# A change to a kernel

A Trainium2 kernel in Tile for eight cores. Each change is traced through the code before it is run; then its result is given, and at the end why.

## The inputs

From the reference program:

~~~python
kernel_name = 'mk_sandwich_d1_jaxref_r4_185ccd'
_drawn_inputs = setup_float32
def setup_float32(seed: int=0):
    np.random.seed(seed)
    _w = jnp.asarray
    def _L0_attn_setup():
        import jax, jax.numpy as jnp
        import numpy as np
        EMBED = 1024
        HEADS = 16
        HEAD_DIM = EMBED // HEADS
        ROT = 64
        B, S = (1, 512)
        MASK_VAL = -1000000000.0
        def _rotate_every_two(x):
            r = jnp.stack((x[..., 1::2], x[..., ::2]), axis=-1)
            return r.reshape(x.shape)
        def _fixed_pos_embedding(seq_len, rot_dim):
            inv_freq = 1.0 / 10000.0 ** (jnp.arange(0, rot_dim, 2, dtype=jnp.float32) / rot_dim)
            t = jnp.arange(seq_len, dtype=jnp.float32)
            sinusoid = jnp.einsum('i,j->ij', t, inv_freq)
            return (jnp.sin(sinusoid), jnp.cos(sinusoid))
        def _apply_rotary(x, sin, cos):
            sin = jnp.repeat(sin[None, :, None, :], 2, axis=3)
            cos = jnp.repeat(cos[None, :, None, :], 2, axis=3)
            return x * cos + _rotate_every_two(x) * sin
        key = jax.random.key(0)
        ks = jax.random.split(key, 5)
        sc = 0.02
        return {'hidden_states': jax.random.normal(ks[0], (B, S, EMBED), jnp.float32), 'Wq': jax.random.normal(ks[1], (EMBED, EMBED), jnp.float32) * sc, 'Wk': jax.random.normal(ks[2], (EMBED, EMBED), jnp.float32) * sc, 'Wv': jax.random.normal(ks[3], (EMBED, EMBED), jnp.float32) * sc, 'Wo': jax.random.normal(ks[4], (EMBED, EMBED), jnp.float32) * sc}
    _L0_attn_in = _L0_attn_setup()
    def _L0_ffn_setup():
        import jax, jax.numpy as jnp
        import numpy as np
        ALPHA = 32
        R = 16
        SCALING = ALPHA / R
        key = jax.random.key(0)
        k1, k2, k3, k4 = jax.random.split(key, 4)
        B_, S, D = (4, 512, 1024)
        H, r, O = (8, R, 1024)
        x = jax.random.normal(k1, (B_, S, D), dtype=jnp.float32)
        A = jax.random.normal(k2, (H, r, D), dtype=jnp.float32) * 0.02
        Bm = jax.random.normal(k3, (H, O, r), dtype=jnp.float32) * 0.02
        Wr = jax.random.normal(k4, (H, D), dtype=jnp.float32) * 0.02
        br = jnp.zeros((H,), dtype=jnp.float32)
        return {'x': x, 'A': A, 'B': Bm, 'Wr': Wr, 'br': br}
    _L0_ffn_in = _L0_ffn_setup()
    _d = {'L0_attn_hidden_states': _L0_attn_in['hidden_states'], 'L0_attn_Wq': _L0_attn_in['Wq'], 'L0_attn_Wk': _L0_attn_in['Wk'], 'L0_attn_Wv': _L0_attn_in['Wv'], 'L0_attn_Wo': _L0_attn_in['Wo'], 'L0_ffn_A': _L0_ffn_in['A'], 'L0_ffn_B': _L0_ffn_in['B'], 'L0_ffn_Wr': _L0_ffn_in['Wr'], 'L0_ffn_br': _L0_ffn_in['br']}
    _x0 = _d['L0_attn_hidden_states']
    _d['L0_attn_hidden_states'] = jax.random.normal(jax.random.fold_in(jax.random.key(0), 1), (4, 512, 1024), dtype=_x0.dtype)
    del _x0
    return _d
def setup_float32(seed=0):
    import zlib
    import numpy as np
    out = dict(_drawn_inputs(seed))
    spreads = {'L0_ffn_br': (0.0, 0.1)}
    factors = {}
    for name, (base, spread) in spreads.items():
        noise = np.random.default_rng([zlib.crc32(name.encode()), seed]).standard_normal(out[name].shape)
        drawn = base * np.exp(spread * noise) if base else spread * noise
        out[name] = jnp.asarray(drawn.astype(out[name].dtype))
    for name, factor in factors.items():
        out[name] = (out[name] * factor).astype(out[name].dtype)
    return out
def setup_inputs():
    return {k: jnp.asarray(v).astype(jnp.bfloat16) for k, v in setup_float32(0).items()}
~~~

## The kernel

This version passes the check below.

~~~python
import numpy as np
import ml_dtypes
from concourse import bass, mybir
from concourse.libnrt import (
    PhysicalAddress,
    get_dma_mask_from_physical,
    logical_to_physical_core_id,
)
ACT = mybir.ActivationFunctionType
OP = mybir.AluOpType
AX = mybir.AxisListType
ET = mybir.EngineType
BF = mybir.dt.bfloat16
F32 = mybir.dt.float32
EPS = 1e-5
NEG = -1.0e30
def input_shard_spec():
    return {
        "L0_attn_hidden_states": (("core_a", "core_b"), None, None),
        "L0_attn_Wq": (None, "hbm"),
        "L0_attn_Wk": (None, "hbm"),
        "L0_attn_Wv": (None, "hbm"),
    }
def _rope_table():
    inv = (1.0 / 10000.0 ** (np.arange(0, 64, 2, dtype=np.float32) / 64)).astype(np.float32)
    ang = np.arange(512, dtype=np.float32)[:, None] * inv[None, :]
    s, c = np.sin(ang), np.cos(ang)
    tab = np.zeros((128, 512), np.float32)
    for p in range(128):
        i = (p % 64) // 2
        tab[p] = (c[:, i] + s[:, i]) if p % 2 == 0 else (c[:, i] - s[:, i])
    return 0.25 * tab
def _consts():
    eye = np.eye(128, dtype=np.float32)
    basis = np.zeros((128, 128), np.float32)
    for i in range(0, 128, 2):
        basis[i, i] = basis[i, i + 1] = basis[i + 1, i] = 1.0
        basis[i + 1, i + 1] = -1.0
    r = np.arange(64)
    half = np.where(r[None, :] <= r[:, None], 0.0, NEG)
    lhs0, lhs1 = np.zeros((64, 128)), np.zeros((64, 128))
    lhs0[r, r] = 1.0
    lhs1[r[:63], 64 + r[:63]] = 1.0
    lhs1[63, 0:64] = 1.0
    rhs1 = half.copy()
    rhs1[63] = NEG
    low = np.tile(np.concatenate([lhs0, lhs1, half, rhs1], axis=1), (2, 1))
    return np.concatenate([eye, basis, low], axis=1).astype(ml_dtypes.bfloat16)
def _perm():
    eye = np.eye(128, dtype=np.float32)
    return np.concatenate([eye, np.roll(eye, 64, axis=1)], axis=0).astype(ml_dtypes.bfloat16)
def _pair():
    q = np.arange(128)
    return np.where(q[:, None] % 64 == q[None, :] % 64, 0.5, 0.0).astype(np.float32)
def _route(arm, rank):
    ph = logical_to_physical_core_id(arm.logical - arm.logical % 8 + rank, arm.node_id_4)
    return dict(
        pid=PhysicalAddress.from_phys(ph).pnc,
        routing_id=arm.pa.rid,
        dma_engine_mask=get_dma_mask_from_physical(arm.pa.phys, ph),
    )
def _engines(arm, src, dst):
    base = arm.logical - arm.logical % 8
    ps = logical_to_physical_core_id(base + src, arm.node_id_4)
    pd = logical_to_physical_core_id(base + dst, arm.node_id_4)
    return bin(get_dma_mask_from_physical(ps, pd)).count("1")
def kernel(tc, ins, outs):
    nc = tc.nc
    out = outs[0].ap().flatten_outer_dims()
    consts_d = nc.inline_tensor(_consts())
    rope_d = nc.inline_tensor(_rope_table())
    perm_d = nc.inline_tensor(_perm())
    pair_d = nc.inline_tensor(_pair())
    drams = dict(consts=consts_d, rope=rope_d, perm=perm_d, pair=pair_d)
    with (
        tc.sbuf_pool(name="w", bufs=1) as w,
        tc.sbuf_pool(name="wk", bufs=2) as wk,
        tc.sbuf_pool(name="sm", bufs=4) as sm,
        tc.psum_pool(name="ps", bufs=1) as ps,
    ):
        arecv = [w.tile([128, 4, 64], BF, name=f"arecv{t}") for t in range(4)]
        recv = [w.tile([128, 8, 512], BF, name=f"recv{t}") for t in range(4)]
        with tc.collective(
            replica_groups=[list(range(8))],
            shared_outs=[t[:] for t in arecv + recv],
            sems=8,
        ) as cc:
            _Kernel(tc, nc, ins, out, drams, w, wk, sm, ps, arecv, recv, cc).run()
class _Kernel:
    def __init__(self, tc, nc, ins, out, drams, w, wk, sm, ps, arecv, recv, cc):
        self.tc, self.nc, self.ins, self.out, self.d = tc, nc, ins, out, drams
        self.w, self.wk, self.sm, self.ps = w, wk, sm, ps
        self.arecv, self.recv, self.cc = arecv, recv, cc
    def load(self):
        nc, w, ins = self.nc, self.w, self.ins
        x = ins["L0_attn_hidden_states"]
        pid = nc.sync.partition_id()
        h = pid % 2
        self.xt = xt = w.tile([128, 4, 1024], BF, name="xt")
        self.cst = cst = w.tile([128, 5, 128], BF, name="cst")
        self.wv = w.tile([128, 8, 512], BF, name="wv")
        self.wkk = w.tile([128, 8, 512], BF, name="wkk")
        self.wq = w.tile([128, 8, 512], BF, name="wq")
        self.wo = w.tile([128, 8, 1024], BF, name="wo")
        self.rope = w.tile([128, 512], F32, name="rope")
        self.perm = w.tile([128, 128], BF, name="perm")
        self.pair = w.tile([128, 128], F32, name="pair")
        self.xo = w.tile([128, 4, 512], BF, name="xo")
        self.bn = w.tile([128, 8, 128], BF, name="bn")
        self.an = w.tile([128, 1024], BF, name="an")
        self.wrn = w.tile([8, 1024], BF, name="wrn")
        self.brb = w.tile([128, 8], BF, name="brb")
        nc.scalar.preload_act_table_set("natural_log_exp_and_others")
        for t in range(2):
            nc.sync.dma_start(out=xt[:, t, :], in_=x[0, t * 128:(t + 1) * 128, :])
        nc.scalar.dma_start(out=cst[:], in_=self.d["consts"][:, :].rearrange("p (a c) -> p a c", a=5))
        v = ins["L0_attn_Wv"][:, :].rearrange("(k p) c -> p k c", p=128)
        for g in range(2):
            nc.sync.dma_start(out=self.wv[:, g * 4:(g + 1) * 4, :], in_=v[:, g * 4:(g + 1) * 4, :])
        for t in range(2, 4):
            nc.sync.dma_start(out=xt[:, t, :], in_=x[0, t * 128:(t + 1) * 128, :])
        for g in range(2):
            for tile, name in ((self.wkk, "L0_attn_Wk"), (self.wq, "L0_attn_Wq")):
                v = ins[name][:, :].rearrange("(k p) c -> p k c", p=128)
                nc.sync.dma_start(out=tile[:, :, g * 256:(g + 1) * 256], in_=v[:, :, g * 256:(g + 1) * 256])
            if g == 0:
                nc.sync.dma_start(out=self.rope[:], in_=self.d["rope"][:, :])
        nc.sync.dma_start(out=self.perm[:], in_=self.d["perm"][bass.ds(h * 128, 128), :])
        wod = ins["L0_attn_Wo"]
        for g in range(2):
            row = h * 512 if g == 0 else 512 - h * 512
            nc.sync.dma_start(
                out=self.wo[:, g * 4:(g + 1) * 4, :],
                in_=wod[bass.ds(row, 512), :].rearrange("(k p) c -> p k c", p=128),
            )
        nc.sync.dma_start(out=self.pair[:], in_=self.d["pair"][:, :])
        for t in range(4):
            for g in range(2):
                nc.sync.dma_start(out=self.xo[g * 64:(g + 1) * 64, t, :],
                                  in_=x[0, bass.ds(h * 64 + t * 128, 64), g * 512:(g + 1) * 512])
        nc.sync.dma_start(out=self.an[:], in_=ins["L0_ffn_A"][:, :, :].rearrange("h r d -> (h r) d"))
        nc.sync.dma_start(out=self.wrn[:], in_=ins["L0_ffn_Wr"][:, :])
        nc.sync.dma_start(out=self.bn[:], in_=ins["L0_ffn_B"][:, :, :].rearrange("h (p i) r -> p h (i r)", p=128))
        nc.sync.dma_start(out=self.brb[:], in_=ins["L0_ffn_br"][:].unsqueeze(0).to_broadcast([128, 8]))
        self.ident, self.basis = cst[:, 0, :], cst[:, 1, :]
        self.eps = w.tile([128, 1], F32, name="eps")
        nc.gpsimd.memset(self.eps[:], EPS)
        self.leps = w.tile([128, 1], F32, name="leps")
        nc.gpsimd.memset(self.leps[:], float(np.log(EPS / 256.0)))
        self.vt = w.tile([128, 4, 512], BF, name="vt")
        self.xnT = w.tile([128, 8, 512], BF, name="xnT")
        self.kqT = w.tile([128, 4, 2, 512], BF, name="kqT")
    def mm(self, shape, name="mm"):
        return self.ps.tile(shape, F32, name="mm", bufs=2)
    def tr(self, shape):
        return self.ps.tile(shape, BF, name="tr")
    def rsqrt(self, v, scale, bias):
        nc = self.nc
        lg = self.sm.tile([128, 1], F32, name="lg")
        nc.scalar.activation(lg[:], v, ACT.Ln, bias=bias, scale=scale)
        rs = self.sm.tile([128, 1], F32, name="rs")
        nc.scalar.activation(rs[:], lg[:], ACT.Exp, scale=-0.5)
        return rs[:], lg[:]
    def ln_x(self, t):
        nc, sm, xt = self.nc, self.sm, self.xt
        st = sm.tile([128, 2, 6], F32, name="st")
        for g in range(2):
            nc.vector.bn_stats(st[:, g, :], xt[:, t, g * 512:(g + 1) * 512])
        mv = sm.tile([128, 2], F32, name="mv")
        nc.vector.bn_aggr(mv[:], st[:])
        r, _ = self.rsqrt(mv[:, 1:2], 1.0, self.eps[:])
        xn = self.wk.tile([128, 1024], BF, name="xn")
        nc.vector.tensor_scalar(xn[:], xt[:, t, :], mv[:, 0:1], r, op0=OP.subtract, op1=OP.mult)
        tr = self.tr([128, 8, 128])
        for c in range(8):
            nc.tensor.transpose(tr[:, c, :], xn[:, c * 128:(c + 1) * 128], self.ident)
        nc.vector.tensor_copy(self.xnT[:, :, t * 128:(t + 1) * 128], tr[:])
    def vproj(self, t):
        nc = self.nc
        p = self.mm([128, 512])
        for c in range(8):
            nc.tensor.matmul(p[:], self.xnT[:, c, t * 128:(t + 1) * 128], self.wv[:, c, :], start=c == 0, stop=c == 7)
        nc.scalar.copy(self.vt[:, t, :], p[:])
    def kq_mm(self, j, u):
        nc = self.nc
        p = self.mm([128, 2, 256])
        for i, wt in enumerate((self.wkk, self.wq)):
            for c in range(8):
                nc.tensor.matmul(p[:, i, :], wt[:, c, j * 128:(j + 1) * 128], self.xnT[:, c, u * 256:(u + 1) * 256],
                                 start=c == 0, stop=c == 7)
        raw = self.wk.tile([128, 2, 256], BF, name="kqraw")
        nc.scalar.copy(raw[:], p[:])
        self.kqp[j, u] = p, raw
    def kq_rot(self, j, u):
        nc = self.nc
        p, raw = self.kqp.pop((j, u))
        nc.tensor.matmul(p[:].rearrange("p a b -> p (a b)"), self.basis, raw[:].rearrange("p a b -> p (a b)"),
                         start=True, stop=True)
        nc.vector.tensor_tensor(self.kqT[:, j, :, u * 256:(u + 1) * 256], p[:],
                                self.rope[:, u * 256:(u + 1) * 256].unsqueeze(1).to_broadcast([128, 2, 256]),
                                op=OP.mult)
    def scores(self, t, j):
        nc, kqT = self.nc, self.kqT
        if j == 0:
            self.ssum[t] = self.w.tile([128, 8], F32, name=f"ssum{t}")
        nk = 128 * (t + 1)
        s = self.ps.tile([128, 2, 512], F32, name="s", bufs=2)
        for e in range(2):
            r = slice(64 * e, 64 * e + 64)
            nc.tensor.matmul(s[:, e, 0:nk], kqT[r, j, 1, t * 128:(t + 1) * 128], kqT[r, j, 0, 0:nk],
                             start=True, stop=False, skip_group_check=True)
        for half in range(2):
            for e in range(2):
                r = slice(64 * e, 64 * e + 64)
                c0 = nk - 128 + 64 * half
                nc.tensor.matmul(s[:, e, c0:c0 + 64], self.cst[r, 2 + half, :],
                                 self.cst[r, 4, half * 64:(half + 1) * 64], start=False, stop=True,
                                 skip_group_check=True)
        nm = self.sm.tile([128, 2], F32, name="nm")
        nc.vector.tensor_reduce(nm[:], s[:, :, 0:nk], axis=AX.X, op=OP.max, negate=True)
        p = self.wk.tile([128, 2, 512], BF, name="p", bufs=3)
        for e in range(2):
            nc.scalar.activation(p[:, e, 0:nk], s[:, e, 0:nk], ACT.Exp, bias=nm[:, e:e + 1],
                                 accum_out=self.ssum[t][:, 2 * j + e:2 * j + e + 1])
        self.probs[t, j] = p
    def flip(self, t, j):
        nc = self.nc
        p = self.probs.pop((t, j))
        tr = self.tr([128, 2, 4, 128])
        for e in range(2):
            for k in range(t + 1):
                nc.tensor.transpose(tr[:, e, k, :], p[:, e, k * 128:(k + 1) * 128], self.ident)
        pT = self.wk.tile([128, 2, 4, 128], BF, name="pT", bufs=3)
        if t > 1 and j % 2:
            nc.scalar.copy(pT[:, :, 0:t + 1, :], tr[:, :, 0:t + 1, :])
        else:
            nc.vector.tensor_copy(pT[:, :, 0:t + 1, :], tr[:, :, 0:t + 1, :])
        self.flips[t, j] = pT
    def values(self, t, j):
        nc = self.nc
        if j == 0:
            self.av = self.ps.tile([128, 8, 64], F32, name="av")
        pT = self.flips.pop((t, j))
        for e in range(2):
            hd = 2 * j + e
            for k in range(t + 1):
                nc.tensor.matmul(self.av[:, hd, :], pT[:, e, k, :], self.vt[:, k, hd * 64:(hd + 1) * 64],
                                 start=k == 0, stop=k == t, skip_group_check=True)
    def attn_close(self, t):
        nc, w = self.nc, self.w
        rec = self.sm.tile([128, 8, 1], F32, name="rec")
        nc.vector.reciprocal(rec[:, :, 0], self.ssum[t][:])
        otok = self.wk.tile([128, 8, 64], BF, name="otok")
        nc.vector.tensor_tensor(otok[:], self.av[:], rec[:].to_broadcast([128, 8, 64]), op=OP.mult)
        ot = otok[:].rearrange("p h d -> p (h d)")
        p = self.mm([128, 4, 128])
        for c in range(4):
            nc.tensor.matmul(p[:, c, :], ot[:, c * 128:(c + 1) * 128], self.perm[:], start=True, stop=True,
                             skip_group_check=True)
        asend = w.tile([128, 4, 64], BF, name=f"asend{t}")
        aown = w.tile([128, 4, 64], BF, name=f"aown{t}")
        nc.vector.tensor_copy(asend[:], p[:, :, 64:128])
        nc.scalar.copy(aown[:], p[:, :, 0:64])
        return asend, aown
    def wo_center(self):
        nc, w = self.nc, self.w
        sums = w.tile([128, 8], F32, name="wosum")
        nm = w.tile([128, 8], F32, name="womean")
        for g in range(2):
            c4 = slice(4 * g, 4 * g + 4)
            for c in range(4 * g, 4 * g + 4):
                junk = self.wk.tile([128, 1024], BF, name="junk")
                nc.scalar.activation(junk[:], self.wo[:, c, :], ACT.Copy, accum_out=sums[:, c:c + 1])
            nc.vector.tensor_scalar(nm[:, c4], sums[:, c4], 1.0 / 1024.0, None, op0=OP.mult)
            for c in range(4 * g, 4 * g + 4):
                nc.vector.tensor_scalar(self.wo[:, c, :], self.wo[:, c, :], nm[:, c:c + 1], None, op0=OP.subtract)
    def prepare(self):
        nc, w = self.nc, self.w
        mv = w.tile([128, 4, 2], F32, name="xomv")
        for t in range(4):
            st = self.sm.tile([128, 1, 6], F32, name="sto")
            nc.vector.bn_stats(st[:, 0, :], self.xo[:, t, :])
            nc.vector.bn_aggr(mv[:, t, :], st[:])
        self.aw = aw = w.tile([128, 8, 136], BF, name="aw")
        self.bm = bm = w.tile([128, 1024], BF, name="bm")
        mus = []
        for n, src in ((128, self.an), (8, self.wrn)):
            sm_ = w.tile([n, 1], F32, name=f"asum{n}")
            junk = self.wk.tile([128, 1024], BF, name="junk")
            nc.scalar.activation(junk[0:n, :], src[:], ACT.Copy, accum_out=sm_[:])
            mu = w.tile([n, 1], F32, name=f"amu{n}")
            nc.vector.tensor_scalar(mu[:], sm_[:], 1.0 / 1024.0, None, op0=OP.mult)
            nc.vector.tensor_scalar(src[:], src[:], mu[:], None, op0=OP.subtract)
        bp = w.tile([128, 8, 8, 16], BF, name="bp")
        nc.gpsimd.tensor_copy(bp[:], self.bn[:].rearrange("p h (i r) -> p i h r", i=8))
        yield
        for n, src, col in ((128, self.an, 0), (8, self.wrn, 128)):
            tr = self.tr([128, 8, n])
            for c in range(8):
                nc.tensor.transpose(tr[:, c, :], src[:, c * 128:(c + 1) * 128], self.ident[0:n, 0:n])
            nc.vector.tensor_copy(aw[:, :, col:col + n], tr[:])
            yield
        p = self.mm([128, 8])
        nc.tensor.matmul(p[:], self.pair[:], mv[:].rearrange("p a b -> p (a b)"), start=True, stop=True)
        self.nmx = w.tile([128, 8], F32, name="nmx")
        nc.vector.tensor_scalar(self.nmx[:], p[:], -1.0, None, op0=OP.mult)
        tr = self.tr([128, 8, 128])
        for i in range(8):
            nc.tensor.transpose(tr[:, i, :], bp[:, i, :, :].rearrange("p h r -> p (h r)"), self.ident)
        bsum = w.tile([128, 1], F32, name="bsum")
        braw = w.tile([128, 8, 128], BF, name="braw")
        nc.scalar.activation(braw[:], tr[:], ACT.Copy, accum_out=bsum[:])
        bmu = w.tile([128, 1], F32, name="bmu")
        nc.vector.tensor_scalar(bmu[:], bsum[:], 1.0 / 1024.0, None, op0=OP.mult)
        nc.vector.tensor_scalar(bm[:].rearrange("q (p i) -> q i p", i=8), braw[:], bmu[:], None, op0=OP.subtract)
        yield
        yield
        tr = self.tr([128, 8, 128])
        for c in range(8):
            nc.tensor.transpose(tr[:, c, :], bm[:, c * 128:(c + 1) * 128], self.ident)
        bT = w.tile([128, 8, 128], BF, name="bT")
        nc.vector.tensor_copy(bT[:], tr[:])
        yield
        g = self.mm([128, 128])
        for c in range(8):
            nc.tensor.matmul(g[:], bT[:, c, :], bT[:, c, :], start=c == 0, stop=c == 7)
        self.gram = w.tile([128, 2, 128], BF, name="gram")
        nc.vector.tensor_copy(self.gram[:, 0, :], g[:])
        nc.vector.tensor_tensor(self.gram[:, 1, :], g[:], self.gram[:, 0, :], op=OP.subtract)
    def sumsq(self, src, bias):
        nc = self.nc
        sq = self.sm.tile([128, 1], F32, name="sq")
        junk = self.wk.tile([128, 512], BF, name="junk2")
        nc.scalar.activation(junk[:], src, ACT.Square, bias=bias, accum_out=sq[:])
        p = self.mm([128, 1])
        nc.tensor.matmul(p[:], self.pair[:], sq[:], start=True, stop=True)
        return p
    def post(self, t, aown):
        nc, sm, wk = self.nc, self.sm, self.wk
        y = self.mm([128, 512])
        for c in range(8):
            src = aown if c < 4 else self.arecv[t]
            for g in range(2):
                nc.tensor.matmul(y[g * 64:(g + 1) * 64, :], src[:, c % 4, :], self.wo[:, c, g * 512:(g + 1) * 512],
                                 start=c == 0, stop=c == 7, skip_group_check=True)
        yield
        v1 = self.sumsq(y[:], 0.0)
        r1, _ = self.rsqrt(v1[:], 1.0 / 512.0, self.eps[:])
        yield
        x1 = wk.tile([128, 512], BF, name="x1")
        nc.vector.scalar_tensor_tensor(x1[:], y[:], r1, self.xo[:, t, :], op0=OP.mult, op1=OP.add)
        tr = self.tr([128, 4, 128])
        for c in range(4):
            nc.tensor.transpose(tr[:, c, :], x1[:, c * 128:(c + 1) * 128], self.ident)
        x1T = wk.tile([128, 4, 128], BF, name="x1T")
        nc.vector.tensor_copy(x1T[:], tr[:])
        yield
        r2, l2 = self.rsqrt(self.sumsq(x1[:], self.nmx[:, 2 * t:2 * t + 1])[:], 1.0 / 512.0, self.eps[:])
        w2 = sm.tile([128, 1], F32, name="w2")
        nc.scalar.activation(w2[:], l2, ACT.Exp, bias=self.leps[:])
        lw = self.mm([128, 136])
        for c in range(8):
            for dup in range(2):
                nc.tensor.matmul(lw[dup * 64:(dup + 1) * 64, :], x1T[:, c % 4, (c // 4) * 64:(c // 4 + 1) * 64],
                                 self.aw[:, c, :], start=c == 0, stop=c == 7, skip_group_check=True)
        z = sm.tile([128, 8], F32, name="z")
        nc.vector.scalar_tensor_tensor(z[:], lw[:, 128:136], r2, self.brb[:], op0=OP.mult, op1=OP.add)
        nz = sm.tile([128, 1], F32, name="nz")
        nc.vector.tensor_reduce(nz[:], z[:], axis=AX.X, op=OP.max, negate=True)
        ez = sm.tile([128, 8, 1], F32, name="ez")
        sz = sm.tile([128, 1], F32, name="sz")
        nc.scalar.activation(ez[:, :, 0], z[:], ACT.Exp, bias=nz[:], accum_out=sz[:])
        lo = wk.tile([128, 8, 16], BF, name="lo")
        nc.vector.tensor_tensor(lo[:], lw[:, 0:128].rearrange("p (h r) -> p h r", h=8),
                                ez[:].to_broadcast([128, 8, 16]), op=OP.mult)
        lof = lo[:].rearrange("p h r -> p (h r)")
        e3 = sm.tile([128, 1], F32, name="e3")
        nc.gpsimd.tensor_scalar(e3[:], sz[:], sz[:], w2[:], op0=OP.mult, op1=OP.mult)
        yield
        trl = self.tr([128, 128])
        nc.tensor.transpose(trl[:], lof, self.ident)
        loT = wk.tile([128, 128], BF, name="loT")
        nc.vector.tensor_copy(loT[:], trl[:])
        yield
        u = self.mm([128, 128])
        for i in range(2):
            nc.tensor.matmul(u[:], loT[:], self.gram[:, i, :], start=i == 0, stop=i == 1)
        f = self.mm([128, 512])
        for g in range(2):
            nc.tensor.matmul(f[g * 64:(g + 1) * 64, :], loT[:, g * 64:(g + 1) * 64], self.bm[:, g * 512:(g + 1) * 512],
                             start=True, stop=True, skip_group_check=True)
        junk = wk.tile([128, 128], F32, name="junk3")
        q = sm.tile([128, 1], F32, name="q")
        nc.vector.tensor_tensor_reduce(junk[:], u[:], lof, 1.0, 0.0, OP.mult, OP.add, q[:])
        r3, _ = self.rsqrt(q[:], 1.0 / 1024.0, e3[:])
        nc.vector.scalar_tensor_tensor(self.recv[t][:, 0, :], f[:], r3, x1[:], op0=OP.mult, op1=OP.add)
    def exchange(self, xt=None, asend=None, gts=()):
        nc, cc = self.nc, self.cc
        outv = self.out.rearrange("(b t h k) c -> t k b h c", b=4, t=4, h=2)
        for arm in self.tc.SwitchCoreId([ET.Pool, ET.SP, ET.Activation] if gts else [ET.Pool]):
            r = arm.logical % 8
            if asend is not None:
                cc.remote_dma(self.arecv[xt][:], asend[:], remote_sem=cc.sems[xt], **_route(arm, r ^ 1))
                cc.wait_inc(cc.sems[xt], _engines(arm, r ^ 1, r), acquire=[self.arecv[xt][:]])
            for gt in gts:
                rv = self.recv[gt]
                if r:
                    cc.remote_dma(rv[:, r, :], rv[:, 0, :], remote_sem=cc.sems[4 + gt], **_route(arm, 0))
                    continue
                cc.wait_inc(cc.sems[4 + gt], sum(_engines(arm, q, 0) for q in range(1, 8)), acquire=[rv[:, 1:8, :]])
                for n in range(4):
                    g, hh = n // 2, n % 2
                    eng = nc.scalar if g and gt == 3 else nc.sync
                    eng.dma_start(out=outv[gt, :, :, hh, g * 512:(g + 1) * 512],
                                  in_=rv[g * 64:(g + 1) * 64, hh::2, :])
    def run(self):
        with self.tc.manual_schedule(engines={ET.PE}):
            self.order()
    def warm(self, n):
        if not n:
            return
        d = self.ps.tile([128, 2, 512], F32, name="s", bufs=2)
        for _ in range(n):
            self.nc.tensor.matmul(d[:, 0, :], self.dummy[:, 0:128], self.dummy[:], start=True, stop=True,
                                  skip_group_check=True)
    def order(self):
        self.kqp, self.probs, self.flips, self.ssum, self.alive = {}, {}, {}, {}, []
        self.dummy = self.w.tile([128, 512], BF, name="dummy")
        self.nc.vector.memset(self.dummy[:], 0.0)
        self.load()
        self.warm(11)
        for t in range(4):
            self.ln_x(t)
            self.vproj(t)
        self.kq_mm(0, 0)
        self.kq_mm(1, 0)
        self.kq_rot(0, 0)
        self.kq_mm(2, 0)
        self.kq_rot(1, 0)
        kqs = [(3, 0), (0, 1), (1, 1), (2, 1), (3, 1)]
        rots = [(2, 0)] + kqs
        its = [(t, j) for t in range(4) for j in range(4)]
        posts = []
        def advance():
            for g in list(posts):
                if next(g, posts) is posts:
                    posts.remove(g)
        done = set()
        for n in range(len(its) + 3):
            if n < 16:
                self.scores(*its[n])
            if 2 <= n < 18:
                self.flip(*its[n - 2])
            if kqs:
                self.kq_mm(*kqs.pop(0))
            if rots:
                self.kq_rot(*rots.pop(0))
            advance()
            if n >= 3:
                self.values(*its[n - 3])
                t, j = its[n - 3]
                if t == 0 and j == 0:
                    posts.append(self.prepare())
                if j == 3:
                    asend, aown = self.attn_close(t)
                    gts = []
                    if t >= 2:
                        while self.alive[t - 2] in posts:
                            advance()
                        gts = [t - 2]
                    if t == 0:
                        self.wo_center()
                    self.exchange(t, asend, gts)
                    self.alive.append(self.post(t, aown))
                    posts.append(self.alive[t])
        while self.alive[2] in posts:
            advance()
            self.warm(2)
        self.exchange(gts=[2])
        while posts:
            advance()
            self.warm(4)
        self.exchange(gts=[3])
~~~

## The check

Each version is built for the chip and then run in the instruction-level simulator with its race detector on. The run must end, and the outputs must be finite and agree with the reference within bounds. A version can fail by a data race, a semaphore race, a deadlock, NaN or inf, wrong values, a read of memory that it has not written, or a refusal by the build. The simulator fills memory that was never written with NaN and refuses most reads of bytes that still belong to an earlier tile. Tile gives a tile its slot at its first write; tiles of one tag take their slots in the order in which the code first writes them, while other ready work may be reordered; a deadlock over slots is found when the kernel is built.

## Change 1, to the kernel above

~~~diff
--- before.py
+++ after.py
@@ -85,7 +85,7 @@
             shared_outs=[t[:] for t in arecv + recv],
             sems=8,
         ) as cc:
-            _Kernel(tc, nc, ins, out, drams, w, wk, sm, ps, arecv, recv, cc).run()
+            _Kernel(tc, nc, ins, out, drams, w, wk, sm, ps, arecv, recv, cc).order()
 class _Kernel:
     def __init__(self, tc, nc, ins, out, drams, w, wk, sm, ps, arecv, recv, cc):
         self.tc, self.nc, self.ins, self.out, self.d = tc, nc, ins, out, drams
@@ -327,13 +327,12 @@
         self.gram = w.tile([128, 2, 128], BF, name="gram")
         nc.vector.tensor_copy(self.gram[:, 0, :], g[:])
         nc.vector.tensor_tensor(self.gram[:, 1, :], g[:], self.gram[:, 0, :], op=OP.subtract)
-    def sumsq(self, src, bias):
+    def sumsq(self, src, bias, p):
         nc = self.nc
         sq = self.sm.tile([128, 1], F32, name="sq")
         junk = self.wk.tile([128, 512], BF, name="junk2")
         nc.scalar.activation(junk[:], src, ACT.Square, bias=bias, accum_out=sq[:])
-        p = self.mm([128, 1])
-        nc.tensor.matmul(p[:], self.pair[:], sq[:], start=True, stop=True)
+        nc.tensor.matmul(p, self.pair[:], sq[:], start=True, stop=True, skip_group_check=True)
         return p
     def post(self, t, aown):
         nc, sm, wk = self.nc, self.sm, self.wk
@@ -344,8 +343,9 @@
                 nc.tensor.matmul(y[g * 64:(g + 1) * 64, :], src[:, c % 4, :], self.wo[:, c, g * 512:(g + 1) * 512],
                                  start=c == 0, stop=c == 7, skip_group_check=True)
         yield
-        v1 = self.sumsq(y[:], 0.0)
-        r1, _ = self.rsqrt(v1[:], 1.0 / 512.0, self.eps[:])
+        pp = self.mm([128, 512])
+        v1 = self.sumsq(y[:], 0.0, pp[:, 0:1])
+        r1, _ = self.rsqrt(v1, 1.0 / 512.0, self.eps[:])
         yield
         x1 = wk.tile([128, 512], BF, name="x1")
         nc.vector.scalar_tensor_tensor(x1[:], y[:], r1, self.xo[:, t, :], op0=OP.mult, op1=OP.add)
@@ -355,10 +355,10 @@
         x1T = wk.tile([128, 4, 128], BF, name="x1T")
         nc.vector.tensor_copy(x1T[:], tr[:])
         yield
-        r2, l2 = self.rsqrt(self.sumsq(x1[:], self.nmx[:, 2 * t:2 * t + 1])[:], 1.0 / 512.0, self.eps[:])
+        r2, l2 = self.rsqrt(self.sumsq(x1[:], self.nmx[:, 2 * t:2 * t + 1], pp[:, 1:2]), 1.0 / 512.0, self.eps[:])
         w2 = sm.tile([128, 1], F32, name="w2")
         nc.scalar.activation(w2[:], l2, ACT.Exp, bias=self.leps[:])
-        lw = self.mm([128, 136])
+        lw = pp[:, 8:144]
         for c in range(8):
             for dup in range(2):
                 nc.tensor.matmul(lw[dup * 64:(dup + 1) * 64, :], x1T[:, c % 4, (c // 4) * 64:(c // 4 + 1) * 64],
@@ -382,16 +382,16 @@
         loT = wk.tile([128, 128], BF, name="loT")
         nc.vector.tensor_copy(loT[:], trl[:])
         yield
-        u = self.mm([128, 128])
+        u = pp[:, 144:272]
         for i in range(2):
-            nc.tensor.matmul(u[:], loT[:], self.gram[:, i, :], start=i == 0, stop=i == 1)
-        f = self.mm([128, 512])
+            nc.tensor.matmul(u, loT[:], self.gram[:, i, :], start=i == 0, stop=i == 1, skip_group_check=True)
+        f = y
         for g in range(2):
             nc.tensor.matmul(f[g * 64:(g + 1) * 64, :], loT[:, g * 64:(g + 1) * 64], self.bm[:, g * 512:(g + 1) * 512],
                              start=True, stop=True, skip_group_check=True)
         junk = wk.tile([128, 128], F32, name="junk3")
         q = sm.tile([128, 1], F32, name="q")
-        nc.vector.tensor_tensor_reduce(junk[:], u[:], lof, 1.0, 0.0, OP.mult, OP.add, q[:])
+        nc.vector.tensor_tensor_reduce(junk[:], u, lof, 1.0, 0.0, OP.mult, OP.add, q[:])
         r3, _ = self.rsqrt(q[:], 1.0 / 1024.0, e3[:])
         nc.vector.scalar_tensor_tensor(self.recv[t][:, 0, :], f[:], r3, x1[:], op0=OP.mult, op1=OP.add)
     def exchange(self, xt=None, asend=None, gts=()):
@@ -413,9 +413,6 @@
                     eng = nc.scalar if g and gt == 3 else nc.sync
                     eng.dma_start(out=outv[gt, :, :, hh, g * 512:(g + 1) * 512],
                                   in_=rv[g * 64:(g + 1) * 64, hh::2, :])
-    def run(self):
-        with self.tc.manual_schedule(engines={ET.PE}):
-            self.order()
     def warm(self, n):
         if not n:
             return
@@ -424,10 +421,14 @@
             self.nc.tensor.matmul(d[:, 0, :], self.dummy[:, 0:128], self.dummy[:], start=True, stop=True,
                                   skip_group_check=True)
     def order(self):
-        self.kqp, self.probs, self.flips, self.ssum, self.alive = {}, {}, {}, {}, []
+        self.kqp, self.probs, self.flips, self.ssum, self.alive, self.posts = {}, {}, {}, {}, [], []
         self.dummy = self.w.tile([128, 512], BF, name="dummy")
         self.nc.vector.memset(self.dummy[:], 0.0)
         self.load()
+        with self.tc.manual_schedule(engines={ET.PE}):
+            self.first()
+        self.rest()
+    def first(self):
         self.warm(11)
         for t in range(4):
             self.ln_x(t)
@@ -439,14 +440,26 @@
         self.kq_rot(1, 0)
         kqs = [(3, 0), (0, 1), (1, 1), (2, 1), (3, 1)]
         rots = [(2, 0)] + kqs
+        for n in range(6):
+            self.step(n, kqs, rots)
+    def advance(self):
+        for g in list(self.posts):
+            if next(g, self) is self:
+                self.posts.remove(g)
+    def rest(self):
+        for n in range(6, 19):
+            self.step(n)
+        while self.alive[2] in self.posts:
+            self.advance()
+        self.exchange(gts=[2])
+        with self.tc.manual_schedule(engines={ET.PE}):
+            while self.posts:
+                self.advance()
+                self.warm(4)
+        self.exchange(gts=[3])
+    def step(self, n, kqs=(), rots=()):
         its = [(t, j) for t in range(4) for j in range(4)]
-        posts = []
-        def advance():
-            for g in list(posts):
-                if next(g, posts) is posts:
-                    posts.remove(g)
-        done = set()
-        for n in range(len(its) + 3):
+        if True:
             if n < 16:
                 self.scores(*its[n])
             if 2 <= n < 18:
@@ -455,29 +468,21 @@
                 self.kq_mm(*kqs.pop(0))
             if rots:
                 self.kq_rot(*rots.pop(0))
-            advance()
+            self.advance()
             if n >= 3:
                 self.values(*its[n - 3])
                 t, j = its[n - 3]
                 if t == 0 and j == 0:
-                    posts.append(self.prepare())
+                    self.posts.append(self.prepare())
                 if j == 3:
                     asend, aown = self.attn_close(t)
                     gts = []
                     if t >= 2:
-                        while self.alive[t - 2] in posts:
-                            advance()
+                        while self.alive[t - 2] in self.posts:
+                            self.advance()
                         gts = [t - 2]
                     if t == 0:
                         self.wo_center()
                     self.exchange(t, asend, gts)
                     self.alive.append(self.post(t, aown))
-                    posts.append(self.alive[t])
-        while self.alive[2] in posts:
-            advance()
-            self.warm(2)
-        self.exchange(gts=[2])
-        while posts:
-            advance()
-            self.warm(4)
-        self.exchange(gts=[3])
+                    self.posts.append(self.alive[t])
~~~

### Trace

1. Hunks in the diff's order.
 - `.run()` becomes `.order()`; the `run` method goes. It wrapped everything in `manual_schedule(engines={ET.PE})`.
 - `sumsq` takes its PSUM output `p` as an argument and no longer draws a tile of tag `mm`.
 - `post` draws `pp = self.mm([128, 512])` after its first yield. Column 0 holds the first sum, column 1 the second, 8:144 holds `lw`, 144:272 holds `u`.
 - `f = y`: the last product goes back into the tile `y`.
 - `order` is split: `first` (n = 0..5) under manual PE order, then `rest` (n = 6..18) without it, with the final posts under it again.
 - `advance`, `posts` and the loop body become methods and attributes; `self.warm(2)` is dropped.

2. New names. `self.posts` is set to `[]` in `order` before `load`, and `self.alive` likewise. `next(g, self) is self` uses the object as a sentinel, as `posts` was used before. `kqs` has 5 entries, popped at n = 0..4, and `rots` has 6, popped at n = 0..5. From n = 6 both are `()`, so the `if` tests skip. All kq work is therefore emitted, once each.

3. PSUM space. `mm` has 2 slots of one bank each; `tr` is one bank (8 x 128 x 2 bytes = 2048); `s` has 2 slots of 4096 bytes, or 4 banks; `av` is 8 x 64 x 4 = 2048, one bank. The sum is 2 + 1 + 4 + 1 = 8 banks, unchanged. `pp` at 512 fp32 is exactly one bank, and 272 columns of it are used.

4. Do the several groups inside `pp` spoil each other? The Trainium skill's PSUM page says that a matmul with the first flag clears the written-bits of the bank over the quadrants it writes, not the data. The group at column 0 is a single finished matmul, as is column 1; `lw` rows 0-63 and 64-127 lie in different quadrants, so the interleaved `dup` groups do not clear one another. `u` starts only after `loT`, which derives from `lw`. No open group loses its bits.

5. Does `f = y` overwrite data still wanted? `y` is read by `sumsq(y[:], 0.0, pp[:, 0:1])` and by the `x1` instruction, which is upstream of `loT`. The f matmuls take `loT`, so the data flow places them after both reads. The bytes are safe.

6. The remaining matter is how long the two `mm` slots stay occupied. Formerly `y` ended at `x1`, and each sum, `lw`, `u` and `f` was short. Now `y` lives until `nc.vector.scalar_tensor_tensor(self.recv[t][:, 0, :], f[:], r3, ...)`, and `pp` lives until `tensor_tensor_reduce(junk[:], u, lof, ...)`. Between `pp`'s first write and the end of `post`, both slots of `mm` belong to one post. Which other `mm` tiles come first-written in that window?

7. Running the steps by hand. `prepare` is appended at n = 3, after that step's `advance`. Its resumptions:
 - n = 4: statistics, `bp`; yield.
 - n = 5: `an` transposes; yield.
 - n = 6: `wrn` transposes; yield.
 - n = 7: `p = self.mm([128, 8])`, `nmx`, `bm`; yield.
 - n = 8: the second bare yield.
 - n = 9: `bT`; yield.
 - n = 10: `g = self.mm([128, 128])`, then `gram`; end.

 `attn_close(0)` runs at n = 6 (its[3] = (0, 3)) and draws an `mm` tile; `post(0)` is appended there. The `while self.alive[t - 2]` loop needs t >= 2, so no extra advance occurs before n = 14. Post 0's resumptions:
 - n = 7: `y`.
 - n = 8: `pp`, first sum, `r1`.
 - n = 9: `x1`, `x1T`.
 - n = 10: second sum, `lw`, `lo`.
 - n = 11: `loT`.
 - n = 12: `u`, `f`, `q`, `recv`.

8. First-write order of tag `mm` from n = 6: attn_close(0) `p`, prepare `p`, post(0) `y`, post(0) `pp`, prepare `g`, then attn_close(1) `p` (n = 10). `posts` is [prepare, post 0], so at n = 10 `g` comes after `pp` of n = 8. With two slots, once `y` and `pp` have been written, `g` needs one of them released.

9. Who releases them? `pp` needs its accessors done, among them
 `nc.tensor.matmul(u, loT[:], self.gram[:, i, :], ...)`.
 `gram` is written by `nc.vector.tensor_copy(self.gram[:, 0, :], g[:])`, which reads `g`. So `pp` waits for `gram`, and `gram` waits for `g`. `y` needs its last reader, the `recv` instruction, which takes `r3`; `r3` comes from `q[:]`, which comes from `u`, and so from `gram` again. Both slots wait on `g`, and `g` waits on either slot.

10. Could the freedom of `rest` break this? Without manual PE order, ready work may be moved. The matmuls of `u` are not ready, because their operand does not exist. `g` could escape only by taking a slot before `pp`, yet tiles of one tag take their first writes in code order, and the code writes `pp` two steps earlier. Reordering does not open the cycle.

11. attn_close(1) is a separate question. Its `p` at n = 10 also lies between `pp` and the end of post 0, but nothing in post 0 reads `asend` or `aown` of token block 1. Taken alone, with PE free to reorder, `u` and `f` could move ahead of it, which appears to be why `rest` drops the manual order. That freedom covers this tile; it does not cover `g`, whose result post 0 consumes.

12. Other places. `warm(4)` at the end uses tag `s`, free after the last scores. The `exchange` code, its eight semaphores and its waits are untouched. Dropped `warm(2)` calls only wrote dummy products. Nothing there fails sooner.

13. Weighing. The one fault is a slot cycle: `g` needs a slot held by `y` or `pp` of post 0, and both are held until `u`, which needs `gram`, which needs `g`. It follows from data dependencies and slot counts, not from timing, so it holds on every schedule, and slot deadlocks are found when the kernel is built, before any value or race could show. The forecast is a deadlock at build.

Verdict before the run: it deadlocks (chance of passing: 4 in 100).

### Result

The version deadlocked.

~~~text
concourse.bass_interp.DeadlockException: Deadlock detected!
Tile mm_1876 (needed by I-1877, InstMatmult from kernel.py::326) is waiting for a slot of tag 'mm' (without tag= or offset=, a tile's tag is its name) of pool 'ps' (bufs=2); all of that tag's slots are held by mm_1757, mm_1799.
Tile p_4982 (needed by I-4983, InstActivation from kernel.py::223) is waiting for a slot of tag 'p' (without tag= or offset=, a tile's tag is its name) of pool 'wk' (bufs=3); all of that tag's slots are held by p_3026, p_3074, p_3110.
If the tiles on a line above must be live at the same time, raise bufs= for their tag or give some of them another tag.
Core 0, ins I-1878, InstMatmult from kernel.py::326 deadlocked waiting for instruction I-1877, InstMatmult from kernel.py::326 to start in instruction I-1878
Core 0, ins I-1879, InstMatmult from kernel.py::326 deadlocked waiting for instruction I-1878, InstMatmult from kernel.py::326 to start in instruction I-1879
Core 0, ins I-1886, InstTensorCopy from kernel.py::328 deadlocked waiting for instruction I-1884, InstMatmult from kernel.py::326 to complete in instruction I-1886
Core 0, ins I-1887, InstTensorTensor from kernel.py::329 deadlocked waiting for instruction I-1886, InstTensorCopy from kernel.py::328 to complete in instruction I-1887
Core 0, ins I-1934, InstMatmult from kernel.py::258 deadlocked waiting for instruction I-1877, InstMatmult from
~~~

## Trying a fix

Steps 8 and 9 found this cycle. The message's mm_1876, at line 326, is g of prepare; holders mm_1757 and mm_1799 are likely post 0's y and pp. A repair must take g, and the attn_close tiles of step 11, out of tag mm.

~~~diff
--- before.py
+++ after.py
@@ -254,5 +254,5 @@
         nc.vector.tensor_tensor(otok[:], self.av[:], rec[:].to_broadcast([128, 8, 64]), op=OP.mult)
         ot = otok[:].rearrange("p h d -> p (h d)")
-        p = self.mm([128, 4, 128])
+        p = self.ps.tile([128, 4, 128], F32, name="tr")
         for c in range(4):
             nc.tensor.matmul(p[:, c, :], ot[:, c * 128:(c + 1) * 128], self.perm[:], start=True, stop=True,
@@ -322,5 +322,5 @@
         nc.vector.tensor_copy(bT[:], tr[:])
         yield
-        g = self.mm([128, 128])
+        g = self.ps.tile([128, 128], F32, name="tr")
         for c in range(8):
             nc.tensor.matmul(g[:], bT[:, c, :], bT[:, c, :], start=c == 0, stop=c == 7)
~~~

The bank of tag tr is 2048 bytes; g takes 512 and the attn_close tile exactly 2048, so the total stays 8 banks. Both are released by short reads, and neither needs a later tr tile, so gram can complete while y and pp stay held. The remaining risk is the free PE order: later posts rely on u moving ahead of the next y. Chance of passing: 74 in 100.

The patched version passed the check.

The pass bears out the slot cycle, and the patch cures it; the patched version was not run on a chip. "A repair must take g, and the attn_close tiles" overstates: no run shows that the second move is needed. The single `tr` slot now makes both products take turns with the transposes, an overlap given up. An alternative is to run `prepare` through `gram` before `post(0)` writes `pp`.

## Why change 1 failed

A tile waits while all slots of its tag are held, so at least one holder must be able to reach its last use without that tile's result; here neither `y` nor `pp` could. The rule is in the message's slot line and its `bufs=2`. Before the change `y` ended at `x1`, and the sums, `lw`, `u` and `f` each had a short `mm` tile, so none was held across the wait for `gram`. The tag `p` line is likely a follow-on; its path is not pinned.

On a chip. The build stops while the instructions are being ordered, so no program exists and nothing reaches a chip.

The trace in hindsight. The forecast was right, and step 9 decided it. Steps 7 and 8 supplied the order, and recounting gives the same. The bank sum of 8 in step 3 also holds, but it overcounts slightly: columns 2 to 7 of `pp` are unused, so 266 columns are used, all within the first 272; nothing rests on it. The failing build stopped before any value could test steps 4 and 5; the patched version keeps `pp` and `f = y`, and its values agreed in the check. Step 4 did not say what keeps the second sum out of the `lw` group, and the data flow does not: both write one bank of the one tile `pp`, and Tile keeps two TensorE writes there in the order of the code, in `rest` too. Step 11 guessed at the purpose of dropping the manual order ("appears to be why"); no printed line shows that purpose, the verdict did not rest on it, and the patched version moves that tile to `tr`, so its run does not test the guess. The first result bears out step 10: free PE ordering did not let `g` take a slot before `pp`. The wait on tag `p` was not foreseen. No second fault showed.

To carry over. When a change merges short-lived tiles into longer-lived ones of a tag with few slots, list that tag's first writes in code order across interleaved generators, and check, for each tile first written after the slots are full, that at least one holder can reach its last use without that tile's result.
